# A change to a kernel

A Trainium2 kernel in Tile for eight cores. Each change is traced through the code before it is run; then its result is given, and at the end why.

## The inputs

From the reference program:

~~~python
kernel_name = 'mk_audio_tower_d1_tok_audfeat1024_r4_31e672'
~~~

The reference program's inputs, by name, type and shape, before any split over the cores:

~~~text
x: bfloat16 [32, 375, 80]
L0_tok_W1: bfloat16 [640, 256]
L0_tok_b1: bfloat16 [256]
L0_tok_W2: bfloat16 [256, 256]
L0_tok_b2: bfloat16 [256]
L0_tok_gamma: bfloat16 [256]
L0_tok_beta: bfloat16 [256]
L0_attn_kernel: bfloat16 [3, 16, 256, 64]
L0_attn_WO: bfloat16 [1, 1024, 256]
L0_ffn_shared_up: bfloat16 [1, 256, 1024]
L0_ffn_shared_down: bfloat16 [1, 1024, 256]
L0_ffn_routed_up: bfloat16 [8, 256, 1024]
L0_ffn_routed_down: bfloat16 [8, 1024, 256]
L0_ffn_router_w: bfloat16 [256, 8]
~~~

## The kernel

This version passes the check below. Parts that the changes do not touch are left out, as marked.

~~~python
from contextlib import ExitStack
import concourse.bass as bass
import concourse.tile as tile
from concourse import mybir
from concourse.replica_groups import get_cc_xor_peer_info
BF = mybir.dt.bfloat16
F32 = mybir.dt.float32
ACT = mybir.ActivationFunctionType
ALU = mybir.AluOpType
AX = mybir.AxisListType
B, S, H, D = 4, 93, 16, 64
T = B * S
SB, NO = 96, 5
NB = 8 + NO
NS = 8 * SB + 64 * NO
NCH = (NS + 127) // 128
OFFS = [b * SB if b < 8 else 8 * SB + (b - 8) * 64 for b in range(NB + 1)]
PARTS = [(0, SB), (SB, 512 - SB), (512, 256), (768, NS - 768)]
LINES = [(0, 512), (512, NS - 512)]
SG_AT = {8: (0,), 9: (1, 2), 10: (3, 4), 11: (5, 6), 12: (7, 8)}
SY_AT = {4: (0,), 5: (1,), 6: (2,), 7: (3,), 8: (4,), 9: (5,), 11: (6,)}
COMBINE_AT = {9: (0,), 10: (1, 2), 11: (3, 4), 12: (5, 6)}
GATED_AT = {5: (0,), 6: (1, 2), 7: (3, 4), 8: (5,)}
ST_DVE = (5, 7)
COPY_AT = {5: (2,)}
F16 = mybir.dt.float16
I32 = mybir.dt.int32
TT = 124
EPS = 1e-5
GROUPS = [list(range(8))]
def input_shard_spec():
    return {"x": (("core_a", "core_b", "hbm"), None, None)}
LIMIT = 40.0
def sync_dep(tc, inst, on, kind=mybir.DependencyClass.Sync):
    tc.add_manual_dep(inst.ins, on.ins.name, mybir.DependencyInfo(kind, mybir.DependencyReason.DATA), reason="order")
def kernel(tc, ins, outs):
# ... lines 37 to 41 left out
    ):
        es = ExitStack()
        ep = es.enter_context(tc.sbuf_pool(name="e", bufs=1))
        x = ins["x"]
        xs = ep.tile([93, B, 320], BF, name="xs", tag="t_d", bufs=1)
        xe = ep.tile([B, 320], BF, name="xe")
# ... lines 48 to 50 left out
        CH = [(0, 107), (107, 107), (214, 106)]
        w1 = ep.tile([107, 3, 2, 256], BF, name="w1")
        W1 = ins["L0_tok_W1"].rearrange("(h r) n -> r h n", h=2)
        vec = ep.tile([4, 256], BF, name="vec")
        w2 = ep.tile([128, 2, 256], BF, name="w2")
# ... lines 56 to 61 left out
        wqk = ep.tile([128, 2, 2, 1024], BF, name="wqk")
        wqkv = ep.tile([128, 3, 16, 2, 64], BF, name="wqkv")
        wo = wp.tile([128, 8, 256], BF, name="wo")
        rw = wp.tile([128, 2, 8], BF, name="rw")
        up0 = wp.tile([128, 2, 1024], BF, name="up0")
        dn0 = wp.tile([128, 8, 256], BF, name="dn0")
        wr = wp.tile([128, 8, 4096], BF, name="wr")
        def load_qkv(i, h0, h1):
            return nc.sync.dma_start(out=wqkv[:, i, h0:h1].rearrange("p h k d -> p h (k d)"),
                                     in_=ins["L0_attn_kernel"][i, h0:h1].rearrange("h (p k) d -> p h (k d)", k=2))
# ... lines 72 to 74 left out
        def late_loads(after):
# ... lines 76 to 78 left out
            for e in range(9):
                us = ins["L0_ffn_shared_up"][0] if e == 0 else ins["L0_ffn_routed_up"][e - 1]
                dd = ins["L0_ffn_shared_down"][0] if e == 0 else ins["L0_ffn_routed_down"][e - 1]
                ds.append(nc.sync.dma_start(out=up0[:] if e == 0 else wr[:, e - 1, 0:2048].rearrange("p (k f) -> p k f", k=2),
                                            in_=us.rearrange("(k p) f -> p k f", p=128)))
                ds.append(nc.sync.dma_start(out=dn0[:] if e == 0 else wr[:, e - 1, 2048:4096].rearrange("p (k m) -> p k m", k=8),
                                            in_=dd.rearrange("(k p) m -> p k m", p=128)))
            for d in ds:
                sync_dep(tc, d, after)
        identf = wp.tile([128, 128], F32, name="identf")
# ... lines 89 to 91 left out
        ident = wp.tile([128, 128], BF, name="ident")
        nc.vector.tensor_copy(ident[:], identf[:])
        ones = wp.tile([128, 128], BF, name="ones")
        nc.vector.memset(ones[:], 1.0)
        onesm = wp.tile([128, 128], BF, name="onesm")
        nc.vector.memset(onesm[:], 1.0 / 256)
        onesf = wp.tile([128, 1], F32, name="onesf")
        nc.vector.memset(onesf[:], 1.0)
        onesff = wp.tile([128, 128], F32, name="onesff")
        nc.vector.memset(onesff[:], 1.0)
        mhalf = wp.tile([128, 2], F32, name="mhalf")
        nc.vector.memset(mhalf[:], -0.5)
        epsc = wp.tile([128, 1], F32, name="epsc")
        nc.vector.memset(epsc[:], EPS)
        seli = wp.tile([32, 4], I32, name="seli")
        nc.gpsimd.iota(seli[:], [[-1, 4]], base=4, channel_multiplier=1)
        sel = wp.tile([32, 4], F32, name="sel")
        nc.vector.tensor_scalar(out=seli[:], in0=seli[:], scalar1=3, scalar2=None, op0=ALU.bitwise_and)
        nc.vector.tensor_scalar(out=sel[:], in0=seli[:], scalar1=0.0, scalar2=0.125, op0=ALU.is_equal, op1=ALU.mult)
        nc.vector.tensor_scalar(out=sel[:, 0:4:2], in0=sel[:, 0:4:2], scalar1=-1.0, scalar2=None, op0=ALU.mult)
        iotaS = wp.tile([128, NS], F16, name="iotaS")
        io8 = wp.tile([128, 8], F32, name="io8")
        io96 = wp.tile([128, 2, 8], F32, name="io96")
        io64 = wp.tile([128, 5], F32, name="io64")
        iob = wp.tile([1, NO], F32, name="iob")
        tri = wp.tile([128, 128], BF, name="tri")
        v = ep.tile([93, B, 16, 65], BF, name="v")
        def more_constants():
            nc.gpsimd.memset(v[:, :, :, 64:65], 1.0)
            nc.gpsimd.iota(iotaS[:], [[1, NS]], base=1, channel_multiplier=0, allow_small_or_imprecise_dtypes=True)
            nc.gpsimd.iota(io8[:], [[1, 8]], base=0, channel_multiplier=0, allow_small_or_imprecise_dtypes=True)
            for i in range(2):
                nc.gpsimd.iota(io96[:, i, :], [[SB, 8]], base=i, channel_multiplier=0, allow_small_or_imprecise_dtypes=True)
            nc.gpsimd.iota(io64[:], [[64, 5]], base=SB, channel_multiplier=0, allow_small_or_imprecise_dtypes=True)
            nc.gpsimd.iota(iob[:], [[1, NO]], base=0, channel_multiplier=0, allow_small_or_imprecise_dtypes=True)
            nc.gpsimd.memset(tri[:], 1.0)
            nc.gpsimd.affine_select(out=tri[:], in_=tri[:], compare_op=ALU.is_gt, fill=0.0, base=0,
                                    pattern=[[1, 128]], channel_multiplier=-1)
        more_constants()
        wsq = ep.tile([128, 2], F32, name="wsq")
        junk = ep.tile([128, 2048], BF, name="junk", tag="t_a", bufs=1)
        xT = ep.tile([107, 3, B, 94], BF, name="xT", tag="t_c", bufs=1)
        hhi = sp.tile([128, 2, T], BF, name="hhi")
        hlo = sp.tile([128, 2, T], BF, name="hlo")
        xn = sp.tile([128, 2, T], BF, name="xn")
        with tc.psum_pool(name="p1", bufs=1) as pp:
            pwm = pp.tile([128, 128], F32, name="pwm")
            def warm(n, after=None):
                for _ in range(n):
                    mm = nc.tensor.matmul(pwm[:], ones[:], ones[:], start=True, stop=True)
                    if after is not None:
                        sync_dep(tc, mm, after)
            warm(30)
            for c, (o, n) in enumerate(CH):
                pt = pp.tile([107, B, 94], BF, name="pt", bufs=2)
                if c == 0:
                    px = pp.tile([107, 3, B], BF, name="px", tag="sm")
# ... lines 149 to 152 left out
                for b in range(B):
                    nc.tensor.transpose(pt[0:n, b, 0:93], xs[:, b, o:o + n], ident[0:93, 0:93])
                (nc.vector.tensor_copy if c != 1 else nc.scalar.copy)(xT[0:n, c, :, 0:93], pt[0:n, :, 0:93])
            pv = pp.tile([128, 4, 4], BF, name="pv", tag="sm")
            for m in range(2):
                nc.tensor.transpose(pv[:, m, :], vec[:, m * 128:(m + 1) * 128], ident[0:4, 0:4])
                nc.tensor.transpose(pv[:, 2 + m, :], vec[:, m:256:2], ident[0:4, 0:4])
            vecT = sp.tile([128, 4, 4], F32, name="vecT")
            nc.vector.tensor_copy(vecT[:], pv[:])
            h1f = ep.tile([128, 2, T], F32, name="h1f", tag="t_b", bufs=1)
            h1h = ep.tile([128, 2, T], BF, name="h1h", tag="t_e", bufs=1)
            h1l = ep.tile([128, 2, T], BF, name="h1l", tag="t_f", bufs=1)
            for m in range(2):
                ph = pp.tile([128, T], F32, name="ph", bufs=2)
# ... lines 167 to 176 left out
            h2 = ep.tile([128, 2, T], F32, name="h2")
            st6 = ep.tile([128, 2, 6], F32, name="st6")
            mv = ep.tile([128, 2, 2], F32, name="mv")
            msm = ep.tile([128, 2], F32, name="msm")
            phs = [pp.tile([128, T], F32, name="ph", bufs=2) for m in range(2)]
            for m in range(2):
# ... lines 183 to 188 left out
                if m == 0:
                    nc.scalar.activation(h2[:, m, :], ph[:], ACT.Relu, bias=vecT[:, 2 + m, 1:2], accum_out=msm[:, 0:1])
                    rl = nc.scalar.activation(junk[:, 0:T], h2[:, m, :], ACT.Square, accum_out=msm[:, 1:2])
                else:
                    nc.vector.tensor_scalar(out=h2[:, m, :], in0=ph[:], scalar1=vecT[:, 2 + m, 1:2], scalar2=0.0, op0=ALU.add, op1=ALU.max)
                    nc.vector.bn_stats(st6[:, m, :], h2[:, m, :])
                    nc.vector.tensor_scalar(out=mv[:, 0, :], in0=msm[:], scalar1=1.0 / T, scalar2=None, op0=ALU.mult)
                    nc.vector.bn_aggr(mv[:, m, :], st6[:, m, :])
                    nc.vector.scalar_tensor_tensor(out=mv[:, m, 1:2], in0=mv[:, m, 0:1], scalar=mv[:, m, 0:1], in1=mv[:, m, 1:2],
                                                   op0=ALU.mult, op1=ALU.add)
            ps4 = pp.tile([4, 128], F32, name="ps4", tag="sm")
# ... lines 200 to 202 left out
            mine = ep.tile([4, 128], F32, name="mine")
            mi = nc.vector.tensor_copy(mine[:], ps4[:])
            sync_dep(tc, load_qkv(2, 8, 16), mi)
            every = ep.tile([32, 128], F32, name="every")
# ... lines 207 to 218 left out
            pg = pp.tile([128, 2, 2], F32, name="pg", tag="sm")
            pgi = nc.tensor.matmul(pg[:].rearrange("p a b -> p (a b)"), every[:], sel[:], start=True, stop=True)
            g = ep.tile([128, 2, 2], F32, name="g")
            gi = nc.vector.tensor_copy(g[:], pg[:])
            late_loads(gi)
            warm(38, after=pgi)
            var = ep.tile([128, 2], F32, name="var")
            ab = ep.tile([128, 2, 2], F32, name="ab")
# ... lines 227 to 235 left out
            hT = ep.tile([128, 2, T], F32, name="hT", tag="t_b", bufs=1)
            hsq = ep.tile([128, 2, T], BF, name="hsq", tag="t_c", bufs=1)
# ... lines 238 to 242 left out
            for m in range(2):
                if m == 0:
                    nc.scalar.activation(hT[:, m, :], h2[:, m, :], ACT.Identity, scale=ab[:, 0, m:m + 1], bias=ab[:, 1, m:m + 1])
                else:
                    nc.gpsimd.tensor_scalar(out=hT[:, m, :], in0=h2[:, m, :], scalar1=ab[:, 0, m:m + 1], scalar2=ab[:, 1, m:m + 1],
                                            op0=ALU.mult, op1=ALU.add)
                nc.gpsimd.tensor_tensor(hlo[:, m, :], hT[:, m, :], hhi[:, m, :], ALU.subtract)
            pm = pp.tile([128, T], F32, name="pm")
            pq = pp.tile([128, T], F32, name="pq")
# ... lines 252 to 256 left out
            msq = ep.tile([128, T], F32, name="msq", tag="t_d", bufs=1)
            rstd = ep.tile([128, T], F32, name="rstd", tag="t_e", bufs=1)
            rstdb = ep.tile([128, T], BF, name="rstdb")
            cen = ep.tile([128, 2, T], BF, name="cen", tag="t_f", bufs=1)
            HV = [slice(0, 186), slice(186, 372)]
# ... lines 262 to 268 left out
            for hs in HV:
                nc.vector.tensor_tensor(xn[:, :, hs], cen[:, :, hs], rstdb[:, hs].unsqueeze(1).broadcast_to([128, 2, 186]), ALU.mult)
        flag = sp.tile([1, 1], F32, name="flag")
        fl2 = sp.tile([1, 1], I32, name="fl2")
        acc = sp.tile([128, 3, 256], F32, name="acc")
        allo = [sp.tile([128, 7, 256], BF, name=f"allo{t}") for t in range(3)]
        ob = sp.tile([128, 3, 256], BF, name="ob")
        xfb = sp.tile([128, 3, 256], BF, name="xfb")
        gs = sp.tile([128, 8, T], BF, name="gs")
        xf = sp.tile([128, 3, 256], F32, name="xf")
        oh = sp.tile([124, 3, 2, 8], F32, name="oh")
        ohs = sp.tile([124, 3, 2, 8], F32, name="ohs")
        mk = sp.tile([124, 3, 8], BF, name="mk")
        base1 = sp.tile([124, 3, 8], F32, name="base1")
        s1 = sp.tile([124, 3, 8], F32, name="s1")
        sl0 = sp.tile([124, 3, 2], F32, name="sl0")
        G = sp.tile([124, 3, NS], BF, name="G")
        def one_hot(part, t, sl):
            o, n = PARTS[part]
            ga = sp.tile([124, 576], BF, name="ga", bufs=3)
            gb = sp.tile([124, 576], BF, name="gb", bufs=3)
            nc.vector.tensor_scalar(out=ga[:, 0:n], in0=iotaS[0:124, o:o + n], scalar1=sl[:, t, 0:1], scalar2=None, op0=ALU.is_equal)
            nc.vector.tensor_scalar(out=gb[:, 0:n], in0=iotaS[0:124, o:o + n], scalar1=sl[:, t, 1:2], scalar2=None, op0=ALU.is_equal)
            nc.vector.tensor_tensor(G[:, t, o:o + n], ga[:, 0:n], gb[:, 0:n], ALU.add)
        xTh = sp.tile([128, 2, T], BF, name="xTh")
        lg = sp.tile([124, 3, 8], F32, name="lg")
        m8 = sp.tile([124, 3, 8], F32, name="m8")
        ix = sp.tile([124, 3, 8], mybir.dt.uint32, name="ix")
        def attn_tiles():
            return (ep.tile([128, 2, 8, T], BF, name="qk"), ep.tile([93, B, 1024], BF, name="an"), ep.tile([128, 8, T], BF, name="attnT", tag="t_a", bufs=1),
                    ep.tile([128, 2, T], BF, name="xTl"))
        TG = dict(ph="udA", pl="d", px="xAx")
        qk, an, attnT, xTl = attn_tiles()
        with tc.psum_pool(name="p2", bufs=1) as pp:
            def attn_pv(b, q, pT):
                for hv in range(2):
                    po = pp.tile([93, 2, 2, 65], F32, name="po", tag="A", bufs=3)
# ... lines 306 to 309 left out
                    rc = ep.tile([93, 4], F32, name="rc", bufs=2)
# ... lines 311 to 313 left out
                    nc.vector.tensor_tensor(an[:, b, h0 * 64:h0 * 64 + 256].rearrange("p (h d) -> p h d", d=64), pf[:, :, 0:64],
                                            rc[:].unsqueeze(2).broadcast_to([93, 4, 64]), ALU.mult)
            def attn_tr(b, p0=0, n=8):
                pt = pp.tile([128, 8, 94], BF, name="pt", tag="x", bufs=1)
                for p in range(p0, p0 + n):
                    nc.tensor.transpose(pt[:, p, 0:93], an[:, b, p * 128:(p + 1) * 128], ident[0:93, 0:93])
                nc.scalar.copy(attnT[:, p0:p0 + n, b * S:(b + 1) * S], pt[:, p0:p0 + n, 0:93])
            m2s, r2s, phs2, pxs = {}, {}, {}, {}
            def ln2_mm(t, lo=0, hi=12):
                ts = slice(t * TT, (t + 1) * TT)
                if lo == 0:
                    phs2[t] = pp.tile([124, 256], F32, name="ph", tag=TG["ph"][t], bufs=3 if TG["ph"][t] == "A" else 2)
                ph = phs2[t]
                for n in range(lo, hi):
                    if n < 4:
                        nc.tensor.matmul(ph[:, n % 2:256:2], (hhi if n < 2 else hlo)[:, n % 2, ts], ident[:], start=n == 0, stop=False)
                    else:
                        nc.tensor.matmul(ph[:], attnT[:, n - 4, ts], wo[:, n - 4, :], start=False, stop=n == 11)
            def ln2_stats(t):
                s6 = ep.tile([124, 6], F32, name="s6", bufs=2)
                m2 = m2s[t] = ep.tile([124, 2], F32, name="m2", bufs=3)
                r2 = r2s[t] = ep.tile([124, 1], F32, name="r2", bufs=3)
                nc.vector.bn_stats(s6[:], phs2[t][:])
                nc.vector.bn_aggr(m2[:], s6[:])
                nc.vector.tensor_scalar(out=r2[:], in0=m2[:, 1:2], scalar1=EPS, scalar2=None, op0=ALU.add)
                nc.gpsimd.tensor_tensor(r2[:], r2[:], mhalf[0:124, 0:1], ALU.pow)
            def ln2_xf(t):
                nc.vector.tensor_scalar(out=xf[0:124, t, :], in0=phs2[t][:], scalar1=m2s[t][:, 0:1], scalar2=r2s[t][:],
                                        op0=ALU.subtract, op1=ALU.mult)
                nc.scalar.copy(acc[0:124, t, :], phs2[t][:])
            def ln2_acc(t):
                nc.gpsimd.tensor_tensor(acc[0:124, t, :], acc[0:124, t, :], xf[0:124, t, :], ALU.add)
            def ln2_tr(t):
                ts = slice(t * TT, (t + 1) * TT)
                px = pp.tile([128, 2, TT], F32, name="px", tag=TG["px"][t], bufs=3 if TG["px"][t] == "A" else 1)
                for k in range(2):
                    nc.tensor.transpose(px[:, k, :], xf[0:124, t, k * 128:(k + 1) * 128], identf[0:124, 0:124])
                nc.scalar.copy(xTh[:, :, ts], px[:])
                pxs[t] = px
            def ln2_xl(t):
                ts = slice(t * TT, (t + 1) * TT)
                nc.vector.tensor_tensor(xTl[:, :, ts], pxs[t][:], xTh[:, :, ts], ALU.subtract)
            def ln2_xb(t):
                nc.gpsimd.tensor_copy(xfb[0:124, t, :], xf[0:124, t, :])
            def ln2_lg(t):
                ts = slice(t * TT, (t + 1) * TT)
                pl = pp.tile([124, 8], F32, name="pl", tag=TG["pl"], bufs=3 if TG["pl"] == "A" else 2)
                i = 0
                for src in (xTh, xTl):
                    for k in range(2):
                        nc.tensor.matmul(pl[:], src[:, k, ts], rw[:, k, :], start=i == 0, stop=i == 3)
                        i += 1
                nc.vector.max(m8[:, t, :], pl[:])
                nc.vector.max_index(ix[:, t, :], m8[:, t, :], pl[:])
                return pl
            def keep_lg(t, pl):
                nc.scalar.copy(lg[:, t, :], pl[:])
            def project_qk():
                for j in range(8):
                    for i in range(2):
                        pq = pp.tile([128, T], F32, name="pq", tag="A", bufs=3)
                        for k in range(2):
                            nc.tensor.matmul(pq[:], wqk[:, i, k, j * 128:(j + 1) * 128], xn[:, k, :], start=k == 0, stop=k == 1)
                        (nc.vector.tensor_copy if i else nc.scalar.copy)(qk[:, i, j, :], pq[:])
            for t in range(3):
                nc.gpsimd.memset(allo[t][:], 0.0)
            project_qk()
            def v_half(b, j):
                pq = pp.tile([93, 512], F32, name="pvv", tag="A", bufs=3)
                for k in range(2):
                    nc.tensor.matmul(pq[:], xn[:, k, b * S:(b + 1) * S], wqkv[:, 2, 8 * j:8 * j + 8, k, :], start=k == 0, stop=k == 1)
                (nc.vector.tensor_copy if j else nc.scalar.copy)(v[:, b, 8 * j:8 * j + 8, 0:64], pq[:].rearrange("p (h d) -> p h d", d=64))
            lastexp = [None]
            scl = ep.tile([128, 1], F32, name="scl")
            def scores(b, q):
                bs = slice(b * S, (b + 1) * S)
                pss = [pp.tile([93, 512], F32, name=f"ps{par}", tag="ud"[par], bufs=2) for par in range(2)]
                for j in range(4):
                    for par in range(2):
                        rs = slice(par * 64, par * 64 + 64)
                        nc.tensor.matmul(pss[par][:, j * 93:j * 93 + 93], qk[rs, 1, q * 4 + j, bs], qk[rs, 0, q * 4 + j, bs],
                                         start=True, stop=True)
                pT = ep.tile([93, 2, 4, 93], BF, name="pT", bufs=3)
                for par in range(2):
                    lastexp[0] = nc.scalar.activation(pT[:, par].rearrange("p b c -> p (b c)"), pss[par][:, 0:372], ACT.Exp, scale=scl[0:93, :])
                return pT
            pw = pp.tile([128, 2], F32, name="pw", tag="x", bufs=1)
            nc.tensor.matmul(pw[:], onesff[:], wsq[:], start=True, stop=True)
            nrm = ep.tile([128, 2], F32, name="nrm")
            nc.vector.tensor_copy(nrm[:], pw[:])
            nc.vector.tensor_tensor(nrm[:, 0:1], nrm[:, 0:1], nrm[:, 1:2], ALU.mult)
            nc.vector.tensor_scalar(out=scl[:], in0=nrm[:, 0:1], scalar1=(LIMIT * 256 / 1.05) ** 2, scalar2=1.0 / 65536,
                                    op0=ALU.is_le, op1=ALU.mult)
            nc.vector.tensor_scalar(out=flag[:], in0=nrm[0:1, 0:1], scalar1=(LIMIT * 256 / 1.05) ** 2, scalar2=None, op0=ALU.is_gt)
            pTs = {}
            v_half(0, 0)
# ... lines 410 to 420 left out
            with tc.manual_schedule(engines={mybir.EngineType.PE, mybir.EngineType.Activation, mybir.EngineType.DVE, mybir.EngineType.Pool}):
                def fill(n):
                    pf = pp.tile([93, 2, 512], F32, name="ps", bufs=2)
                    for _ in range(n):
                        nc.tensor.matmul(pf[:, 0, :], ones[:, 0:93], wqk[:, 0, 0, 0:512], start=True, stop=True)
                def shared_up(t, hs=(0, 4)):
                    ts = slice(t * TT, (t + 1) * TT)
                    for h in hs:
                        pu = pp.tile([128, 4, TT], F32, name="su", tag="u", bufs=2)
                        for f in range(4):
                            for k in range(2):
                                nc.tensor.matmul(pu[:, f, :], up0[:, k, (h + f) * 128:(h + f + 1) * 128], xTh[:, k, ts],
                                                 start=k == 0, stop=k == 1)
                        nc.scalar.activation(gs[:, h:h + 4, ts], pu[:], ACT.Gelu)
                def choices(t0, n):
                    ts = slice(t0, t0 + n)
                    nc.vector.tensor_tensor(oh[:, ts], io8[0:124, :].unsqueeze(1).unsqueeze(1).broadcast_to([124, n, 2, 8]),
                                            ix[:, ts, 0:2].unsqueeze(3).broadcast_to([124, n, 2, 8]), ALU.is_equal)
                    nc.vector.tensor_tensor(mk[:, ts], oh[:, ts, 0, :], oh[:, ts, 1, :], ALU.add)
                def static_slots(pq, t0, n):
                    ts = slice(t0, t0 + n)
                    nc.vector.tensor_tensor(base1[:, ts], pq[:], io96[0:124, 1:2, :].broadcast_to([124, n, 8]), ALU.add)
                    nc.vector.scalar_tensor_tensor(out=s1[:, ts], in0=pq[:], scalar=float(SB), in1=base1[:, ts], op0=ALU.is_lt, op1=ALU.mult)
                    nc.vector.tensor_tensor(ohs[:, ts], oh[:, ts], s1[:, ts].unsqueeze(2).broadcast_to([124, n, 2, 8]), ALU.mult)
                    nc.vector.tensor_reduce(sl0[:, ts], ohs[:, ts], AX.X, ALU.add)
                def fill(n):
                    pf = pp.tile([93, 512], F32, name="pf", tag="u", bufs=2)
                    for _ in range(n):
                        nc.tensor.matmul(pf[:], ones[:, 0:93], up0[:, 0, 0:512], start=True, stop=True)
                pls, pa = {}, {}
                def shared_down(t, lo=0, hi=8):
                    if lo == 0:
                        pa[t] = pp.tile([124, 256], F32, name=f"pa{t}", tag="A", bufs=3)
                    for f in range(lo, hi):
                        nc.tensor.matmul(pa[t][:], gs[:, f, t * TT:(t + 1) * TT], dn0[:, f, :], start=f == 0, stop=False)
                ln2_mm(0, 0, 8)
                attn_pv(3, 0, pTs.pop(6))
                ln2_mm(0, 8, 12)
                attn_pv(3, 1, pTs.pop(7))
                attn_tr(3, 0, 4)
                ln2_stats(0)
                ln2_mm(1)
                attn_tr(3, 4, 4)
                ln2_stats(1)
                ln2_xf(0)
                ln2_mm(2)
                ln2_tr(0)
                ln2_stats(2)
                ln2_xf(1)
                ln2_xl(0)
                shared_up(0, (0,))
                ln2_tr(1)
                ln2_xf(2)
                pls[0] = ln2_lg(0)
                ln2_tr(2)
                keep_lg(0, pls[0])
                for t in range(3):
                    ln2_xb(t)
                ln2_xl(1)
                shared_up(0, (4,))
                pls[1] = ln2_lg(1)
                keep_lg(1, pls[1])
                ln2_xl(2)
                pls[2] = ln2_lg(2)
                choices(0, 3)
                shared_up(1)
                keep_lg(2, pls[2])
                pq = pp.tile([124, 3, 8], F32, name="pq", tag="d", bufs=2)
                nc.tensor.matmul(pq[:], tri[0:124, 0:124], mk[:], start=True, stop=False)
                nc.tensor.matmul(pq[:, 1, :], ones[0:124, 0:124], mk[:, 0, :], start=False, stop=False)
                for t in range(2):
                    nc.tensor.matmul(pq[:, 2, :], ones[0:124, 0:124], mk[:, t, :], start=False, stop=t == 1)
                static_slots(pq, 0, 3)
                for t in range(3):
                    one_hot(0, t, sl0)
                shared_up(2)
                shared_down(0)
                for t in range(3):
                    ln2_acc(t)
                pc = pp.tile([128, 8], F32, name="pc", tag="x", bufs=1)
                for t in range(3):
                    nc.tensor.matmul(pc[:], ones[0:124, :], mk[:, t, :], start=t == 0, stop=t == 2)
            es.close()
            ep = es.enter_context(tc.sbuf_pool(name="f", bufs=1))
            nc.gpsimd.memset(ob[96:128, :, :], 0.0)
            es2 = ExitStack()
            ET = mybir.EngineType
            es2.enter_context(tc.manual_schedule(engines={ET.PE, ET.Activation, ET.DVE, ET.Pool}))
            cmp = ep.tile([128, 8, 5], F32, name="cmp")
            nb = ep.tile([128, 8], F32, name="nb")
            ni = ep.tile([128, 8], F32, name="ni")
            en = ep.tile([128, 8], F32, name="en")
            st = ep.tile([128, 8], F32, name="st")
            sb = ep.tile([124, 3, 8], F32, name="sb")
            sl = ep.tile([124, 3, 2], F32, name="sl")
            def overflow_blocks():
                nc.vector.tensor_tensor(cmp[:], pc[:].unsqueeze(2).broadcast_to([128, 8, 5]),
                                        io64[:].unsqueeze(1).broadcast_to([128, 8, 5]), ALU.is_gt)
                nc.vector.tensor_reduce(nb[:], cmp[:], AX.X, ALU.add)
                nc.vector.tensor_tensor_scan(en[:], onesf[:].broadcast_to([128, 8]), nb[:], 0.0, ALU.mult, ALU.add)
                nc.vector.scalar_tensor_tensor(out=ni[:], in0=nb[:], scalar=64.0, in1=io96[:, 0, :], op0=ALU.mult, op1=ALU.add)
                nc.vector.tensor_scalar(out=st[:], in0=en[:], scalar1=64.0, scalar2=float(7 * SB), op0=ALU.mult, op1=ALU.add)
                nc.vector.tensor_tensor(st[:], st[:], ni[:], ALU.subtract)
            def all_slots():
                nc.vector.tensor_tensor(sb[:], base1[:], st[0:124, :].unsqueeze(1).broadcast_to([124, 3, 8]), ALU.add)
                nc.vector.scalar_tensor_tensor(out=sb[:], in0=s1[:], scalar=0.0, in1=sb[:], op0=ALU.is_equal, op1=ALU.mult)
                nc.vector.tensor_tensor(sb[:], sb[:], s1[:], ALU.add)
                nc.vector.tensor_tensor(ohs[:], oh[:], sb[:].unsqueeze(2).broadcast_to([124, 3, 2, 8]), ALU.mult)
                nc.vector.tensor_reduce(sl[:], ohs[:], AX.X, ALU.add)
            xg = ep.tile([128, 2, NS], BF, name="xg")
            def gather(oc, w):
                for m in range(2):
                    pg = pp.tile([128, 512], F32, name="pg", tag="d", bufs=2)
                    for t in range(3):
                        nc.tensor.matmul(pg[:, 0:w], xfb[0:124, t, m * 128:(m + 1) * 128], G[:, t, oc:oc + w], start=t == 0, stop=t == 2)
                    (nc.vector.tensor_copy if m and oc == 0 else nc.scalar.copy)(xg[:, m, oc:oc + w], pg[:, 0:w])
            shared_down(1, 0, 4)
            gather(*PARTS[0])
            shared_down(1, 4, 8)
            ex = ep.tile([124, 3, 8], F32, name="ex")
            dn_ = ep.tile([124, 3, 8], F32, name="dn_")
            sm = ep.tile([124, 3], F32, name="sm")
            gt = ep.tile([124, 3, 2], F32, name="gt")
            ab2 = ep.tile([124, 3, 2], F32, name="ab2")
            nc.vector.tensor_tensor(ex[:], m8[:], m8[:, :, 0:1].broadcast_to([124, 3, 8]), ALU.subtract)
            nc.scalar.activation(ex[:], ex[:], ACT.Tanh, scale=0.5)
            for t in range(3):
                one_hot(1, t, sl0)
            ce = ep.tile([1, NO, 8], F32, name="ce")
            be = ep.tile([1, NO], F32, name="be")
            bi = ep.tile([1, NO], I32, name="bi")
            def overflow_experts():
                nc.vector.tensor_tensor(ce[:], iob[:].unsqueeze(2).broadcast_to([1, NO, 8]),
                                        en[0:1, :].unsqueeze(1).broadcast_to([1, NO, 8]), ALU.is_ge)
                nc.vector.tensor_reduce(be[:], ce[:], AX.X, ALU.add)
                nc.vector.tensor_scalar(out=bi[:], in0=be[:], scalar1=7.0, scalar2=None, op0=ALU.min)
                nc.vector.scalar_tensor_tensor(out=fl2[:], in0=en[0:1, 7:8], scalar=float(NO), in1=flag[:], op0=ALU.is_gt, op1=ALU.max)
            def gates_a():
                nc.vector.tensor_scalar(out=dn_[:], in0=ex[:], scalar1=-1.0, scalar2=1.0, op0=ALU.mult, op1=ALU.add)
                nc.vector.reciprocal(dn_[:], dn_[:])
                nc.vector.scalar_tensor_tensor(out=ex[:], in0=ex[:], scalar=1.0, in1=dn_[:], op0=ALU.add, op1=ALU.mult)
            def gates_b():
                nc.vector.tensor_reduce(sm[:], ex[:], AX.X, ALU.add)
                nc.vector.reciprocal(sm[:], sm[:])
                nc.vector.tensor_tensor(gt[:], ex[:, :, 0:2], sm[:].unsqueeze(2).broadcast_to([124, 3, 2]), ALU.mult)
            def gates_c():
                dl = ep.tile([124, 3, 2], F32, name="dl")
                nc.vector.tensor_tensor(dl[:, :, 0], sl[:, :, 1], sl[:, :, 0], ALU.subtract)
                nc.vector.tensor_tensor(dl[:, :, 1], gt[:, :, 1], gt[:, :, 0], ALU.subtract)
                nc.vector.reciprocal(dl[:, :, 0], dl[:, :, 0])
                nc.vector.tensor_tensor(ab2[:, :, 0], dl[:, :, 0], dl[:, :, 1], ALU.mult)
                nc.vector.tensor_tensor(ab2[:, :, 1], ab2[:, :, 0], sl[:, :, 0], ALU.mult)
                nc.vector.tensor_tensor(ab2[:, :, 1], gt[:, :, 0], ab2[:, :, 1], ALU.subtract)
            Gg = ep.tile([124, 3, NS], BF, name="Gg")
            lis = {}
            def gate_line(i):
                o, n = LINES[i // 3]
                t = i % 3
                lis[i] = ep.tile([124, 576], BF, name="li", bufs=6)
                nc.gpsimd.tensor_scalar(out=lis[i][:, 0:n], in0=iotaS[0:124, o:o + n], scalar1=ab2[:, t, 0:1], scalar2=ab2[:, t, 1:2],
                                        op0=ALU.mult, op1=ALU.add)
            def gated(i):
                o, n = LINES[i // 3]
                nc.vector.tensor_tensor(Gg[:, i % 3, o:o + n], lis[i][:, 0:n], G[:, i % 3, o:o + n], ALU.mult)
            wbs = {}
            def copy_weights(o):
                wc = wbs[o] = ep.tile([128, 4096], BF, name="wc", bufs=NO)
                _, (ev,) = nc.values_load_multi_w_load_instructions(
                    bi[0:1, o:o + 1], engines=[ET.Pool], min_val=0, max_val=7,
                    skip_runtime_bounds_check_because="the value was clamped to 7 and counts from 0")
                nc.gpsimd.tensor_copy(wc[:], wr[:, ev, :])
            def copy_half(o, h):
                if h == 0:
                    wbs[o] = ep.tile([128, 4096], BF, name="wc", bufs=NO)
                _, (ev,) = nc.values_load_multi_w_load_instructions(
                    bi[0:1, o:o + 1], engines=[ET.DVE], min_val=0, max_val=7,
                    skip_runtime_bounds_check_because="the value was clamped to 7 and counts from 0")
                hs = slice(h * 2048, h * 2048 + 2048)
                nc.vector.tensor_copy(wbs[o][:, hs], wr[:, ev, hs])
            g1s = {}
            def weights(b):
                return wr[:, b, :] if b < 8 else wbs[b - 8][:]
            yT = ep.tile([128, 2, NS], BF, name="yT")
            def block_up(b):
                wb = weights(b)
                o, n = OFFS[b], OFFS[b + 1] - OFFS[b]
                g1s[b] = ep.tile([128, 8, SB], BF, name="g1", bufs=3)
                w = 4 if n > 64 else 8
                for h in range(0, 8, w):
                    pu = pp.tile([128, 512], F32, name="pub", tag="u", bufs=2)
                    for f in range(w):
                        for k in range(2):
                            nc.tensor.matmul(pu[:, f * n:f * n + n], wb[:, k * 1024 + (h + f) * 128:k * 1024 + (h + f + 1) * 128],
                                             xg[:, k, o:o + n], start=k == 0, stop=k == 1)
                    nc.scalar.activation(g1s[b][:, h:h + w, 0:n], pu[:, 0:w * n].rearrange("p (f n) -> p f n", n=n), ACT.Gelu)
            def block_down(b):
                wb = weights(b)
                o, n = OFFS[b], OFFS[b + 1] - OFFS[b]
                pd = pp.tile([128, 2, SB], F32, name="pd", tag="d", bufs=2)
                for m in range(2):
                    for f in range(8):
                        nc.tensor.matmul(pd[:, m, 0:n], wb[:, 2048 + f * 256 + m * 128:2048 + f * 256 + (m + 1) * 128], g1s[b][:, f, 0:n],
                                         start=f == 0, stop=f == 7)
                nc.vector.tensor_copy(yT[:, :, o:o + n], pd[:, :, 0:n])
            STs = {}
            def scatter_g(i):
                n = min(128, NS - i * 128)
                pt = pp.tile([128, 3, 128], BF, name="pt", tag="x", bufs=1)
                for t in range(3):
                    nc.tensor.transpose(pt[0:n, t, 0:TT], Gg[:, t, i * 128:i * 128 + n], ident[0:124, 0:124])
                STs[i] = ep.tile([128, 3, TT], BF, name="ST", bufs=NCH)
                (nc.vector.tensor_copy if i in ST_DVE else nc.scalar.copy)(STs[i][0:n], pt[0:n, :, 0:TT])
            def scatter_y(i):
                py = pp.tile([128, 2, 128], BF, name="py", tag="d", bufs=2)
                for m in range(2):
                    nc.tensor.transpose(py[:, m, :], yT[:, m, i * 128:i * 128 + 128], ident[:])
                ys[i] = ep.tile([128, 256], BF, name="y", bufs=NCH)
                nc.vector.tensor_copy(ys[i][:], py[:].rearrange("p a b -> p (a b)"))
            def last_down():
                wb = weights(NB - 1)
                pd = pp.tile([64, 256], F32, name="pdl", tag="d", bufs=2)
                for f in range(8):
                    nc.tensor.matmul(pd[:], g1s[NB - 1][:, f, 0:64], wb[:, 2048 + f * 256:2048 + (f + 1) * 256], start=f == 0, stop=f == 7)
                ys[NCH - 1] = ep.tile([128, 256], BF, name="y", bufs=NCH)
                nc.vector.tensor_copy(ys[NCH - 1][0:64], pd[:])
            def combine(i):
                n = min(128, NS - i * 128)
                for t in range(3):
                    nc.tensor.matmul(pa[t][:], STs[i][0:n, t, :], ys[i][0:n], start=False, stop=i == NCH - 1)
            ys = {}
            for b in range(NB + 1):
                if b < NB:
                    block_up(b)
                if b == 0:
                    shared_down(2)
                    block_down(0)
                    gather(SB, 192)
                    overflow_blocks()
                    overflow_experts()
                    for o in range(2):
                        copy_weights(o)
                if b == 1:
                    gather(SB + 192, 320 - SB)
                if b in (4, 7):
                    gather(*PARTS[(b + 2) // 3])
                for i in SG_AT.get(b, ())[0:1]:
                    scatter_g(i)
                for i in COMBINE_AT.get(b, ()):
                    combine(i)
                if b == NB:
                    scatter_y(7)
                    last_down()
                elif b >= 2:
                    block_down(b - 1)
                if b < 3:
                    one_hot(2, b, sl0)
                if b == 2:
                    all_slots()
                if 3 <= b < 6:
                    one_hot(3, b - 3, sl)
                if 1 <= b < 4:
                    (gates_a, gates_b, gates_c)[b - 1]()
                if b == 3:
                    for i in range(6):
                        gate_line(i)
                for i in SG_AT.get(b, ())[1:]:
                    scatter_g(i)
                for i in SY_AT.get(b, ()):
                    scatter_y(i)
                for i in GATED_AT.get(b, ()):
                    gated(i)
                if 7 <= b < 11:
                    copy_half(3 + (b - 7) // 2, (b - 7) % 2)
                for o in COPY_AT.get(b, ()):
                    copy_weights(o)
            for i in (NCH - 2, NCH - 1):
                combine(i)
# ... lines 698 to 702 left out
        with tc.If(fl > 0):
            ep = es.enter_context(tc.sbuf_pool(name="z", bufs=1))
            TG.update(ph="AAA", pl="A", px="xxx")
            with tc.psum_pool(name="pz", bufs=1) as pp:
                wqk = ep.tile([128, 2, 2, 1024], BF, name="wqk")
                wqkv = ep.tile([128, 3, 16, 2, 64], BF, name="wqkv")
                v = ep.tile([93, B, 16, 65], BF, name="v")
# ... lines 710 to 718 left out
                for b in range(B):
# ... lines 720 to 722 left out
                    for q in range(2):
                        ps = pp.tile([93, 2, 512], F32, name="ps", bufs=2)
                        mx = ep.tile([93, 2, 4], F32, name="mx")
                        pe = ep.tile([93, 2, 4, 93], BF, name="pe")
# ... lines 727 to 731 left out
                        nc.vector.tensor_reduce(mx[:], ps[:, :, 0:372].rearrange("p a (b c) -> p a b c", c=93), AX.X, ALU.max)
                        nc.vector.tensor_scalar(out=mx[:], in0=mx[:], scalar1=-1.0 / 65536, scalar2=None, op0=ALU.mult)
                        for par in range(2):
                            for j in range(4):
                                nc.scalar.activation(pe[:, par, j, :], ps[:, par, j * 93:j * 93 + 93], ACT.Exp, scale=1.0 / 65536,
                                                     bias=mx[:, par, j:j + 1])
                        pt = pp.tile([93, 8, 94], BF, name="fpt", tag="x", bufs=1)
                        pT = ep.tile([93, 2, 4, 93], BF, name="pT", bufs=2)
# ... lines 740 to 746 left out
                for t in range(3):
# ... lines 748 to 750 left out
                    ln2_tr(t)
                    ln2_xl(t)
                    ln2_xb(t)
                    keep_lg(t, ln2_lg(t))
                    ln2_acc(t)
                ixf = ep.tile([124, 3, 2], F32, name="ixf")
                nc.vector.tensor_copy(ixf[:], ix[:, :, 0:2])
                oh = ep.tile([124, 3, 2, 8], F32, name="oh")
                nc.vector.tensor_tensor(oh[:], io8[0:124, :].unsqueeze(1).unsqueeze(1).broadcast_to([124, 3, 2, 8]),
                                        ixf[:].unsqueeze(3).broadcast_to([124, 3, 2, 8]), ALU.is_equal)
                gd = ep.tile([124, 3, 8], F32, name="gd")
                ex = ep.tile([124, 3, 8], F32, name="ex")
                sm = ep.tile([124, 3], F32, name="sm")
                nc.vector.tensor_tensor(gd[:], oh[:, :, 0, :], oh[:, :, 1, :], ALU.add)
                nc.vector.tensor_tensor(ex[:], lg[:], m8[:, :, 0:1].broadcast_to([124, 3, 8]), ALU.subtract)
                nc.scalar.activation(ex[:], ex[:], ACT.Exp)
                nc.vector.tensor_reduce(sm[:], ex[:], AX.X, ALU.add)
                nc.vector.reciprocal(sm[:], sm[:])
                nc.vector.tensor_tensor(gd[:], gd[:], ex[:], ALU.mult)
                nc.vector.tensor_tensor(gd[:], gd[:], sm[:].unsqueeze(2).broadcast_to([124, 3, 8]), ALU.mult)
                for e in range(9):
                    wu = up0[:].rearrange("p k f -> p (k f)") if e == 0 else wr[:, e - 1, 0:2048]
                    wd = dn0[:].rearrange("p f m -> p (f m)") if e == 0 else wr[:, e - 1, 2048:4096]
                    g1 = ep.tile([128, 8, T], BF, name="g1", bufs=2)
                    for f in range(8):
                        pu = pp.tile([128, 2, 512], F32, name="ps", bufs=2)
# ... lines 777 to 780 left out
                    for t in range(3):
                        pd = pp.tile([124, 256], F32, name="pd", tag="A", bufs=3)
                        for f in range(8):
                            nc.tensor.matmul(pd[:], g1[:, f, t * TT:(t + 1) * TT], wd[:, f * 256:(f + 1) * 256], start=f == 0, stop=f == 7)
                        if e == 0:
                            nc.vector.tensor_tensor(acc[0:124, t, :], pd[:], acc[0:124, t, :], ALU.add)
                        else:
                            nc.vector.scalar_tensor_tensor(out=(ob if e == 8 else acc)[0:124, t, :], in0=pd[:], scalar=gd[:, t, e - 1:e],
                                                           in1=acc[0:124, t, :], op0=ALU.mult, op1=ALU.add)
            es.close()
        with tc.collective(replica_groups=GROUPS, shared_outs=[a[:] for a in allo], sems=3) as cc:
            for arm in tc.SwitchCoreId([mybir.EngineType.Pool], n=128):
                rank = arm.logical % 8
                base = arm.logical - rank
                if rank:
                    peer = get_cc_xor_peer_info(arm.logical, rank)
                    for t in range(3):
                        cc.remote_dma(allo[t][:, rank - 1, :], ob[:, t, :], remote_sem=cc.sems[t], pid=peer.peer_pid,
                                      routing_id=peer.peer_routing_id, dma_engine_mask=peer.peer_dma_mask)
                else:
                    cc.wait_entry_barrier(synchronizes=[a[:] for a in allo])
                    n = sum(get_cc_xor_peer_info(base + r, r).peer_dma_mask.bit_count() for r in range(1, 8))
# ... lines 803 to 806 left out
        for t in range(3):
            (nc.scalar if t == 1 else nc.sync).dma_start(out=ov[:, 1:8, t], in_=allo[t][0:124, :, :])
~~~

## The check

Each version is built for the chip and then run in the instruction-level simulator with its race detector on. The run must end, and the outputs must be finite and agree with the reference within bounds. A version can fail by a data race, a semaphore race, a deadlock, NaN or inf, wrong values, a read of memory that it has not written, or a refusal by the build. The simulator fills memory that was never written with NaN and refuses most reads of bytes that still belong to an earlier tile. Tile gives a tile its slot at its first write; tiles of one tag take their slots in the order in which the code first writes them, while other ready work may be reordered; a deadlock over slots is found when the kernel is built. The race detector takes semaphore waits and drains, with what follows from them, as order. Queue order serves between TensorE's matmuls and transposes, except in the row-tile case below; on another engine it does not order a compute instruction's write after an earlier compute instruction's read, whatever the distance. It also counts as data races, when nothing orders them, two engines on one PSUM bank and 32-partition quadrant, reads included; two matmuls from different row tiles of one tiling mode into one bank and quadrant; and two Pool instructions in which different Q7 cores both read or both write the same 16 partitions, the cores being counted from each operand's start partition. A wait on an engine's compute instruction covers its earlier compute instructions. Most reads of SBUF or PSUM bytes last written under another tensor's name are refused, padding included.

## Change 1, to the kernel above

~~~diff
--- before.py
+++ after.py
@@ -478,9 +478,9 @@
                     ln2_xb(t)
                 ln2_xl(1)
                 shared_up(0, (4,))
+                ln2_xl(2)
                 pls[1] = ln2_lg(1)
                 keep_lg(1, pls[1])
-                ln2_xl(2)
                 pls[2] = ln2_lg(2)
                 choices(0, 3)
                 shared_up(1)
@@ -514,7 +514,7 @@
             sb = ep.tile([124, 3, 8], F32, name="sb")
             sl = ep.tile([124, 3, 2], F32, name="sl")
             def overflow_blocks():
-                nc.vector.tensor_tensor(cmp[:], pc[:].unsqueeze(2).broadcast_to([128, 8, 5]),
+                nc.vector.tensor_tensor(cmp[:], pcs[:].unsqueeze(2).broadcast_to([128, 8, 5]),
                                         io64[:].unsqueeze(1).broadcast_to([128, 8, 5]), ALU.is_gt)
                 nc.vector.tensor_reduce(nb[:], cmp[:], AX.X, ALU.add)
                 nc.vector.tensor_tensor_scan(en[:], onesf[:].broadcast_to([128, 8]), nb[:], 0.0, ALU.mult, ALU.add)
@@ -530,10 +530,11 @@
             xg = ep.tile([128, 2, NS], BF, name="xg")
             def gather(oc, w):
                 for m in range(2):
-                    pg = pp.tile([128, 512], F32, name="pg", tag="d", bufs=2)
+                    one = m == 1 and oc == SB
+                    pg = pp.tile([128, 512], F32, name="pg", tag="x" if one else "d", bufs=1 if one else 2)
                     for t in range(3):
                         nc.tensor.matmul(pg[:, 0:w], xfb[0:124, t, m * 128:(m + 1) * 128], G[:, t, oc:oc + w], start=t == 0, stop=t == 2)
-                    (nc.vector.tensor_copy if m and oc == 0 else nc.scalar.copy)(xg[:, m, oc:oc + w], pg[:, 0:w])
+                    (nc.vector.tensor_copy if m and oc <= SB else nc.scalar.copy)(xg[:, m, oc:oc + w], pg[:, 0:w])
             shared_down(1, 0, 4)
             gather(*PARTS[0])
             shared_down(1, 4, 8)
@@ -542,6 +543,8 @@
             sm = ep.tile([124, 3], F32, name="sm")
             gt = ep.tile([124, 3, 2], F32, name="gt")
             ab2 = ep.tile([124, 3, 2], F32, name="ab2")
+            pcs = ep.tile([128, 8], F32, name="pcs")
+            nc.vector.tensor_copy(pcs[:], pc[:])
             nc.vector.tensor_tensor(ex[:], m8[:], m8[:, :, 0:1].broadcast_to([124, 3, 8]), ALU.subtract)
             nc.scalar.activation(ex[:], ex[:], ACT.Tanh, scale=0.5)
             for t in range(3):
@@ -613,11 +616,13 @@
                             nc.tensor.matmul(pu[:, f * n:f * n + n], wb[:, k * 1024 + (h + f) * 128:k * 1024 + (h + f + 1) * 128],
                                              xg[:, k, o:o + n], start=k == 0, stop=k == 1)
                     nc.scalar.activation(g1s[b][:, h:h + w, 0:n], pu[:, 0:w * n].rearrange("p (f n) -> p f n", n=n), ACT.Gelu)
-            def block_down(b):
+            def block_down(b, between=None):
                 wb = weights(b)
                 o, n = OFFS[b], OFFS[b + 1] - OFFS[b]
                 pd = pp.tile([128, 2, SB], F32, name="pd", tag="d", bufs=2)
                 for m in range(2):
+                    if m and between:
+                        between()
                     for f in range(8):
                         nc.tensor.matmul(pd[:, m, 0:n], wb[:, 2048 + f * 256 + m * 128:2048 + f * 256 + (m + 1) * 128], g1s[b][:, f, 0:n],
                                          start=f == 0, stop=f == 7)
@@ -653,8 +658,7 @@
                     block_up(b)
                 if b == 0:
                     shared_down(2)
-                    block_down(0)
-                    gather(SB, 192)
+                    block_down(0, lambda: gather(SB, 192))
                     overflow_blocks()
                     overflow_experts()
                     for o in range(2):
~~~

### Trace

1. The diff, hunk by hunk.
 - `ln2_xl(2)` moves ahead of `ln2_lg(1)` and `keep_lg(1, pls[1])`. It is a VectorE read of `pxs[2]` (PSUM tag x) that writes `xTl` columns 248:372.
 - `overflow_blocks` reads `pcs` (SBUF) in place of `pc` (PSUM tag x).
 - In `gather`, the m=1 tile with oc == 96 takes tag "x", bufs 1. The copy for m=1 goes to VectorE for oc 0 and 96.
 - New tile `pcs` [128, 8] F32 in pool "f", with a VectorE copy from `pc`.
 - `block_down` takes `between`, called before the m=1 matmuls.
 - At b == 0, `gather(SB, 192)` runs inside `block_down(0)` instead of after it.

2. Moved `ln2_xl(2)`: are its inputs written by then? It runs `tensor_tensor(xTl[:, :, ts], pxs[t][:], xTh[:, :, ts], ALU.subtract)` with t=2. `ln2_tr(2)` stands before `keep_lg(0, ...)`; it writes `px` by two transposes, runs `nc.scalar.copy(xTh[:, :, ts], px[:])`, and sets `pxs[2]`. Both inputs therefore precede the new place in the text. The ScalarE copy and the VectorE subtract read the same bank, but the subtract also needs the `xTh` that the copy writes, so that dependency separates the two bank reads.

3. Does the move create a cycle? VectorE now runs xl(1), xl(2), then `max` and `max_index` for t=1. xl(2) waits on TensorE transposes and a ScalarE copy, both placed before `shared_up(0, (4,))`. The transposes wait for `xf` of t=2 (`ln2_xf(2)`, earlier on VectorE) and for the single x slot. That slot's earlier holder is `px` of t=0, last read by `ln2_xl(0)`, which is earlier still. Nothing xl(2) waits for comes after it. `ln2_lg(1)` reads `xTl` 124:248, written by xl(1), and those columns are disjoint from 248:372. `ln2_lg(2)` reads 248:372 and still follows. The move is sound.

4. `pl` slots (tag d, bufs 2): t=0 and t=1 hold two, and t=2 needs t=0 freed. Its readers are `max`, `max_index` and `keep_lg(0)`, all placed before `ln2_lg(2)`. The move only shifts a subtract that already stood between them.

5. `pcs`: who writes it, and before which read? `nc.vector.tensor_copy(pcs[:], pc[:])` writes all 128 x 8 elements. The only read is in `overflow_blocks`, called at b == 0 inside the later loop. The function is defined above the tile, but the name is resolved at the call. `pc` itself gets three matmuls into `[128, 8]`, start at t=0 and stop at t=2, with `ones[0:124, :]` as the stationary operand, so all 128 partitions are written. The copy has one PSUM input; a VectorE read from PSUM is legal. Growth is 32 bytes of data per partition before padding.

6. Operands of the changed comparison: `pcs[:].unsqueeze(2).broadcast_to([128, 8, 5])` and `io64` are both in SBUF from partition 0. They start in the same quadrant, so the Trainium skill's VectorE page, whose hang condition needs two SBUF inputs starting in different quadrants, is not met. Shapes agree: [128, 8, 5] on all three operands.

7. The x slot: does the new `pg` overwrite `pc` before it is read? The order of first writes under tag x is px(2), pc, pg(m=1, oc=96), then `pt` in `scatter_g` at b=8. `pc` now has one reader, the `pcs` copy, issued on VectorE before `one_hot(1, ...)`, well before b == 0. The release of `pc` waits only on that copy. Had `overflow_blocks` still read `pc`, the order would conflict, since it comes after the gather; the second hunk removes that read. No other printed line reads `pc`.

8. Sizes: `pg` is 512 F32 = 2048 bytes, exactly one bank; the other x tiles are smaller (`pt` of `attn_tr` is 8 x 94 x 2 = 1504 bytes). Tags u 2, d 2, A 3, x 1 make 8 banks, as before.

9. `block_down(0, between)` by hand. Under d, the two `pg` tiles of `gather(*PARTS[0])` occupy both slots. `pd` takes the first when ScalarE has copied m=0. TensorE issues 8 matmuls into `pd[:, 0, 0:96]`, then `between`: 3 matmuls into `pg` m=0 (d, the second slot, freed by the VectorE copy of the oc=0 m=1 tile), 3 into `pg` m=1 (x), then 8 into `pd[:, 1, 0:96]`. Could `pg` m=0 wait on `pd`? No, two slots hold both. Could `pg` m=1 wait on `pd`? With tag d it would need `pd` freed, and `pd` is freed only by the yT copy after its m=1 matmuls, a cycle. Tag x avoids precisely that, as `one = m == 1 and oc == SB` is true here with oc = 96.

10. Does interruption spoil accumulation? `pd` is 2 x 96 x 4 = 768 bytes in one bank. The m=0 group has reached f == 7 before `between`, and the gather's starts clear bits only in other banks. By the PSUM page of the Trainium skill `first_mm` clears bits, not data, over its own bank. The start of m=1 clears m=0's bits, but nothing accumulates into m=0 afterwards.

11. VectorE order at b=0: the copy of `xg[:, 1, 96:288]`, the yT copy, then `overflow_blocks`. The first waits for TensorE work placed before pd m=1 and the second for pd m=1; TensorE in that stretch waits on VectorE only for earlier work (`pcs`, `one_hot(1)`, the PARTS[0] copy). ScalarE has the Gelus of block 0, whose inputs are `xg` 0:96 and `up` weights, and then the copy of m=0. No waits form a loop.

12. Data of the gather: it reads `G[:, t, 96:288]`. PARTS[1] is (96, 416), written by `one_hot(1, t, sl0)` for all three t before the loop. `xfb` comes from `ln2_xb`. `block_up(1)` reads `xg[:, k, 96:192]`, written by both copies; the VectorE and ScalarE halves are disjoint in m. VectorE reads bank x while ScalarE reads a bank of d, so there is no shared bank.

13. Later trips: at b=1, oc = 288 makes `one` false and `oc <= SB` false, so tag d and ScalarE as before; its first d tile waits for `pd(0)`, freed by the yT copy, and its second for `pg` m=0, freed by ScalarE. At b=4 and b=7, oc = 512 and 768 behave alike. `block_down(b - 1)` passes no `between`. At b=8 `scatter_g(0)` takes x after the VectorE copy of `pg`, which is long past.

14. Weighing: no fault follows from the printed lines. The riskiest new access is the m=1 gather into the single x slot inside an open `pd`; it is closed by `nc.vector.tensor_copy(pcs[:], pc[:])`, which ends the life of `pc` before the loop. The forecast is that the version passes.

Verdict before the run: it passes the check (chance of passing: 95 in 100).

### Result

The version passed the check.

## Why change 1 passed

A near version deadlocked:

~~~text
concourse.bass_interp.DeadlockException: Deadlock detected!
Tile pg_1220 (needed by I-1221, InstMatmult from kernel.py::536) is waiting for a slot of tag 'x' of pool 'p2' (bufs=1); all of that tag's slots are held by pc_1110.
If the tiles on a line above must be live at the same time, raise bufs= for their tag or give some of them another tag.
Core 0, ins I-1222, InstMatmult from kernel.py::536 deadlocked waiting for instruction I-1221, InstMatmult from kernel.py::536 to start in instruction I-1222
Core 0, ins I-1223, InstMatmult from kernel.py::536 deadlocked waiting for instruction I-1222, InstMatmult from kernel.py::536 to start in instruction I-1223
[cut]
~~~

From that version to this one:

~~~diff
--- before.py
+++ after.py
@@ -515,5 +515,5 @@
             sl = ep.tile([124, 3, 2], F32, name="sl")
             def overflow_blocks():
-                nc.vector.tensor_tensor(cmp[:], pc[:].unsqueeze(2).broadcast_to([128, 8, 5]),
+                nc.vector.tensor_tensor(cmp[:], pcs[:].unsqueeze(2).broadcast_to([128, 8, 5]),
                                         io64[:].unsqueeze(1).broadcast_to([128, 8, 5]), ALU.is_gt)
                 nc.vector.tensor_reduce(nb[:], cmp[:], AX.X, ALU.add)
@@ -544,4 +544,6 @@
             gt = ep.tile([124, 3, 2], F32, name="gt")
             ab2 = ep.tile([124, 3, 2], F32, name="ab2")
+            pcs = ep.tile([128, 8], F32, name="pcs")
+            nc.vector.tensor_copy(pcs[:], pc[:])
             nc.vector.tensor_tensor(ex[:], m8[:], m8[:, :, 0:1].broadcast_to([124, 3, 8]), ALU.subtract)
             nc.scalar.activation(ex[:], ex[:], ACT.Tanh, scale=0.5)
~~~

The change could most easily have broken at tag "x", which has one slot. The gather's m=1 tile for `oc == SB` now takes that slot inside `block_down(0, lambda: gather(SB, 192))`, right after `pc` in the order of first writes. The slot can pass on only when every reader of `pc` is done.

`nc.vector.tensor_copy(pcs[:], pc[:])`, written before the block loop, is now the only printed reader of `pc`. `overflow_blocks` reads `pcs[:]` from SBUF, so the release of `pc` waits for nothing that stands behind the gather.

In the near version `overflow_blocks` still read `pc[:]`, and it is called after `block_down(0, ...)`. On VectorE it stands behind the `xg` copy of the new tile and behind the `yT` copy. Those wait for TensorE's gather matmuls, which wait for the slot that `pc` holds until `overflow_blocks` has run. That is a cycle, and the message states its slot half: `pg_1220` waits for tag 'x' and "all of that tag's slots are held by pc_1110". The deciding rule, that a tile waits for a slot of its tag until the holder is released, comes from the message; the order that closes the cycle comes from the code.

Tag "x" for that tile also avoids a third "d" tile while `pd` is open. A version without it was not run.

On a chip. No chip run of this version is shown, and a pass in the simulator leaves that open.

The trace in hindsight. The forecast was right. Step 7 decided it: it lists `px`, `pc`, `pg` as the x order, sees that the `pcs` copy leaves `pc` with one early reader, and states that an `overflow_blocks` still reading `pc` would conflict. The near version's run bears this out.

Step 9 is loose, not false, in its slot labels, which can only mean the slots of the two PARTS[0] tiles: "`pd` takes the first when ScalarE has copied m=0", and `pg` m=0 in "the second slot". Before PARTS[0]'s tiles, tag d held `pl` and `pq`; which physical slot each gets is not fixed by the code. Its conclusion stands, since two d slots hold `pd` and one `pg`.

Step 9's claim that with tag "d" the m=1 tile would need `pd` freed, a cycle, does not follow. Here the m=1 tile would wait for a slot only while both d slots are held, and the slot of `pg` m=0 comes free once ScalarE has copied it, which waits for no later TensorE work. That version was not run. Step 13's pairing of the b=1 tiles with `pd(0)` and `pg` m=0 is likewise not fixed by the code; its conclusion stands, since both holders are released without waiting for the b=1 gather. No step rested on left-out lines.

To carry over. When a tile is moved onto a single-slot tag and its first write is moved earlier, list every reader of that slot's previous holder and check that none stands, on its in-order engine, behind work that needs the new tile.
